# Rescheduling of shared and routed expert tiles, the xs scatter, the y loads and combines, and extra PE warm-up matmuls

A Trainium2 kernel in raw Bass, reviewed for correctness before it was run.

## The reference

~~~python
import numpy as np
import jax
import jax.numpy as jnp
def _softmax(x, axis=-1):
    return jax.nn.softmax(x, axis=axis)
def _gelu(x):
    return jax.nn.gelu(x, approximate=True)
def _silu(x):
    return jax.nn.silu(x)
def _sigmoid(x):
    return jax.nn.sigmoid(x)
def _layernorm(x, axis=-1, eps=1e-05):
    m = jnp.mean(x, axis=axis, keepdims=True)
    v = jnp.var(x, axis=axis, keepdims=True)
    return (x - m) / jnp.sqrt(v + eps)
def _scatter_add(tgt, idx, src, axis=0):
    return tgt.at[idx].add(src)
def _segment_sum(src, seg, n):
    return jax.ops.segment_sum(src, seg, n)
kernel_name = 'mk_prb_d1_jaxref_r8_d2275f'
def setup_inputs(seed: int=0):
    np.random.seed(seed)
    _w = jnp.asarray
    def _L0_attn_setup():
        import jax, jax.numpy as jnp
        import numpy as np
        B, S, E, H = (2, 256, 128, 8)
        DH = E // H
        F = DH // 2
        key = jax.random.key(seed)
        ks = jax.random.split(key, 7)
        sc = E ** (-0.5)
        return {'x': jax.random.normal(ks[0], (B, S, E), dtype=jnp.float32), 'Wq': jax.random.normal(ks[1], (E, E), dtype=jnp.float32) * sc, 'Wk': jax.random.normal(ks[2], (E, E), dtype=jnp.float32) * sc, 'Wv': jax.random.normal(ks[3], (E, E), dtype=jnp.float32) * sc, 'norm_w': jnp.ones((H, DH), dtype=jnp.float32), 'Wo': jax.random.normal(ks[4], (E, E), dtype=jnp.float32) * sc, 'bo': jnp.zeros((E,), dtype=jnp.float32), 'diff_weight': jnp.float32(0.2)}
    _L0_attn_in = _L0_attn_setup()
    def _L0_ffn_setup():
        import jax, jax.numpy as jnp
        import numpy as np
        D_MODEL, FF_DIM = (128, 256)
        N_SHARED, N_ROUTED, TOP_K = (1, 8, 2)
        BATCH, SEQ = (2, 256)
        key = jax.random.key(seed)
        ks = jax.random.split(key, 8)
        init = lambda k, shape: jax.random.normal(k, shape, jnp.float32) * 0.02
        x = jax.random.normal(ks[0], (BATCH, SEQ, D_MODEL), jnp.float32)
        Wg = init(ks[1], (D_MODEL, N_ROUTED))
        Ws1 = init(ks[2], (D_MODEL, FF_DIM))
        Ws3 = init(ks[3], (D_MODEL, FF_DIM))
        Ws2 = init(ks[4], (FF_DIM, D_MODEL))
        We1 = init(ks[5], (N_ROUTED, D_MODEL, FF_DIM))
        We3 = init(ks[6], (N_ROUTED, D_MODEL, FF_DIM))
        We2 = init(ks[7], (N_ROUTED, FF_DIM, D_MODEL))
        return {'x': x, 'Wg': Wg, 'Ws1': Ws1, 'Ws3': Ws3, 'Ws2': Ws2, 'We1': We1, 'We3': We3, 'We2': We2}
    _L0_ffn_in = _L0_ffn_setup()
    _d = {'L0_attn_x': _L0_attn_in['x'], 'L0_attn_Wq': _L0_attn_in['Wq'], 'L0_attn_Wk': _L0_attn_in['Wk'], 'L0_attn_Wv': _L0_attn_in['Wv'], 'L0_attn_norm_w': _L0_attn_in['norm_w'], 'L0_attn_Wo': _L0_attn_in['Wo'], 'L0_attn_bo': _L0_attn_in['bo'], 'L0_attn_diff_weight': _L0_attn_in['diff_weight'], 'L0_ffn_Wg': _L0_ffn_in['Wg'], 'L0_ffn_Ws1': _L0_ffn_in['Ws1'], 'L0_ffn_Ws3': _L0_ffn_in['Ws3'], 'L0_ffn_Ws2': _L0_ffn_in['Ws2'], 'L0_ffn_We1': _L0_ffn_in['We1'], 'L0_ffn_We3': _L0_ffn_in['We3'], 'L0_ffn_We2': _L0_ffn_in['We2']}
    _x0 = _d['L0_attn_x']
    _d['L0_attn_x'] = jax.random.normal(jax.random.fold_in(jax.random.key(seed), 1), (8, 512, 128), dtype=_x0.dtype)
    del _x0
    return _d
def reference(L0_attn_x, L0_attn_Wq, L0_attn_Wk, L0_attn_Wv, L0_attn_norm_w, L0_attn_Wo, L0_attn_bo, L0_attn_diff_weight, L0_ffn_Wg, L0_ffn_Ws1, L0_ffn_Ws3, L0_ffn_Ws2, L0_ffn_We1, L0_ffn_We3, L0_ffn_We2):
    def _L0_attn_ref(x, Wq, Wk, Wv, norm_w, Wo, bo, diff_weight):
        import jax, jax.numpy as jnp
        import numpy as np
        B, S, E, H = (2, 256, 128, 8)
        DH = E // H
        F = DH // 2
        b, s, e = x.shape
        qs = (x @ Wq.T).reshape(b, s, H, 2, F)
        ks_ = (x @ Wk.T).reshape(b, s, H, 2, F)
        vs = (x @ Wv.T).reshape(b, s, H, DH)
        scale = F ** (-0.5)
        scores = jnp.einsum('bqhif,bkhif->ibhqk', qs, ks_) * scale
        atts = jax.nn.softmax(scores, axis=-1)
        att = atts[0] - diff_weight * atts[1]
        o = jnp.einsum('bhqk,bkhe->bqhe', att, vs)
        eps = jnp.finfo(o.dtype).eps
        rms = jax.lax.rsqrt(jnp.mean(o * o, axis=(-2, -1), keepdims=True) + eps)
        normed = (o * rms * norm_w).reshape(b, s, e)
        return (normed @ Wo.T + bo) * (1.0 - diff_weight)
    def _L0_ffn_ref(x, Wg, Ws1, Ws3, Ws2, We1, We3, We2):
        import jax, jax.numpy as jnp
        import numpy as np
        D_MODEL, FF_DIM = (128, 256)
        N_SHARED, N_ROUTED, TOP_K = (1, 8, 2)
        BATCH, SEQ = (2, 256)
        B, S, d = x.shape
        E = Wg.shape[1]
        xf = x.reshape(-1, d)
        T = xf.shape[0]
        gates = jax.nn.sigmoid(xf @ Wg)
        vals, idx = jax.lax.top_k(gates, TOP_K)
        vals = vals / vals.sum(axis=-1, keepdims=True)
        w = jnp.zeros((T, E), x.dtype).at[jnp.arange(T)[:, None], idx].add(vals)
        shared = jax.nn.silu(xf @ Ws1) * (xf @ Ws3) @ Ws2
        h = jax.nn.silu(jnp.einsum('td,edf->tef', xf, We1)) * jnp.einsum('td,edf->tef', xf, We3)
        routed = jnp.einsum('tef,efd,te->td', h, We2, w)
        out = (shared + routed) / (N_SHARED + TOP_K)
        return out.reshape(B, S, d)
    x = L0_attn_x
    xn = _layernorm(x, axis=-1)
    x = x + _L0_attn_ref(xn, L0_attn_Wq, L0_attn_Wk, L0_attn_Wv, L0_attn_norm_w, L0_attn_Wo, L0_attn_bo, L0_attn_diff_weight) + _L0_ffn_ref(xn, L0_ffn_Wg, L0_ffn_Ws1, L0_ffn_Ws3, L0_ffn_Ws2, L0_ffn_We1, L0_ffn_We3, L0_ffn_We2)
    return x
_drawn_inputs = setup_inputs
def setup_inputs(seed=0):
    import zlib
    import numpy as np
    out = dict(_drawn_inputs(seed))
    spreads = {'L0_attn_norm_w': (1.0, 0.2), 'L0_attn_bo': (0.0, 0.1)}
    factors = {'L0_ffn_Wg': 8.0,
     'L0_ffn_Ws1': 8.0,
     'L0_ffn_Ws3': 8.0,
     'L0_ffn_Ws2': 8.0,
     'L0_ffn_We1': 8.0,
     'L0_ffn_We3': 8.0,
     'L0_ffn_We2': 8.0}
    for name, (base, spread) in spreads.items():
        noise = np.random.default_rng([zlib.crc32(name.encode()), seed]).standard_normal(out[name].shape)
        drawn = base * np.exp(spread * noise) if base else spread * noise
        out[name] = jnp.asarray(drawn.astype(out[name].dtype))
    for name, factor in factors.items():
        out[name] = (out[name] * factor).astype(out[name].dtype)
    return out
~~~

## The kernel before

This version passed the check below.

Parts that the change does not touch are left out, as marked.

~~~python
import concourse.bass as bass
from concourse import mybir
from contextlib import ExitStack
def differential_attention_moe_block(
    nc: bass.Bass,
    x_in: bass.AP,
    wqkv: bass.AP,
    wo: bass.AP,
    norm_w: bass.AP,
    bo: bass.AP,
    diff_weight: bass.AP,
    wgate: bass.AP,
    wexp: bass.AP,
    out: bass.AP,
):
    f32 = mybir.dt.float32
    f32r = mybir.dt.float32r
    bf16 = mybir.dt.bfloat16
    i32 = mybir.dt.int32
    ALU = mybir.AluOpType
    ACT = mybir.ActivationFunctionType
    AX = mybir.AxisListType.X
    BATCH, SEQ, D = x_in.shape
    P = 128
    H, DH, MAPS = 8, 16, 2
    FD = DH // MAPS
    HM = H * MAPS
    E = wgate.shape[1]
    FF = 256
    FC = FF // P
    TOPK, SHARED = 2, 1
    QT = SEQ // P
    NT = BATCH * QT
    PARTS, BAND, BANDS = 2, 32, 4
    STEP = PARTS * PARTS
    COLS = HM // BANDS
    HC = COLS // 2
    GROUPS = HM // 4
    QUADS = GROUPS * QT
    SLOTS = BATCH * QUADS
    SCALE = float(FD) ** -0.5
    LN_EPS, RMS_EPS = 1e-5, 2.0 ** -23
    VW, NP = 32, 12
    TOK = 256
    SH_TILES = BATCH * SEQ // TOK
    PIECES = BATCH * SEQ * TOPK // P + E
    RT_TILES = PIECES * P // TOK
    TILES = SH_TILES + RT_TILES
    ROWS = RT_TILES * TOK
    CMAX = BATCH * SEQ // P
    NW = 3
    POST = 7
    LEAD = 11
    RT_AT = [38 + 2 * r for r in range(RT_TILES)]
    SH_AT = [0, 2] + list(range(8, 36, 2))
    TILE_AT = sorted(SH_AT + RT_AT)
    LOAD_Y0 = RT_AT[-1] + 5
    COMBINE_AT = [SLOTS - LEAD + b for b in range(BATCH)]
    NORM_AT = [None, None] + [x - 13 for x in range(2, BATCH)]
    Z_AT = [-7, -3]
    PREFIX_AT = 4
    SCAT0 = 9
    FILLS, FILL_ROWS, FILL_EARLY = 12, 6, 6
    RING4 = 4 * (SLOTS - LEAD)
    W = D + 1
    NX = 4
    q_places, k_places = ((0, 1), (2, 3)), ((0, 2), (1, 3))
    TOKENS = BATCH * SEQ
    xs = nc.dram_tensor("xs", (ROWS, W), f32, kind="Internal").ap()
    yt = nc.dram_tensor("yt", (TOPK * TOKENS + P, D), f32, kind="Internal").ap()
    def tile_at(slot):
        return TILE_AT.index(slot) if slot in TILE_AT else None
    def routed(j):
        return RT_AT.index(TILE_AT[j]) if j is not None and TILE_AT[j] in RT_AT else None
    def shared(j):
        return SH_AT.index(TILE_AT[j]) if j is not None and TILE_AT[j] in SH_AT else None
    def tile_of(r):
        return TILE_AT.index(RT_AT[r])
    def weigh_at(slot):
        even = slot + 2 - slot % 2
        if slot % 2 == 0 or even >= SLOTS or tile_at(even) is not None:
            return even, 1
        return (even, 3) if even % 4 == 0 else (even + 1, 1)
    def rest(slot):
        return 3 if slot >= 0 and slot % 2 == 0 else 1
    def norm_at(slot):
        return NORM_AT.index(slot) if slot in NORM_AT else None
    ctx = ExitStack()
    with ctx:
        def sb(name, shape, dt=f32):
            return ctx.enter_context(nc.sbuf_tensor(name, shape, dt))
        def pb(name):
            return ctx.enter_context(nc.psum_tensor(name, [P, SEQ], f32))
        def sem(name):
            return ctx.enter_context(nc.semaphore(name))
        ident = sb("ident", [P, P])
        ident_b = sb("ident_b", [P, P], bf16)
        tri = sb("tri", [P, P])
        ones_w = sb("ones_w", [P, P])
# ... lines 100 to 171 left out
        S = [pb(f"S{i}") for i in range(2)]
        ST = [pb(f"ST{i}") for i in range(2)]
        O = pb("O")
        F = [pb(f"F{i}") for i in range(3)]
        def st_bank(n):
            return ST[n % 2] if n < RING4 or n % 4 < 2 else S[n % 2]
        def s_bank(n):
            return S[n % 2] if n >= 4 * LEAD else (S[0], S[1], ST[0], ST[1], O)[n % 5]
        s_x = [sem(f"x_loaded{b}") for b in range(BATCH)]
        s_wqkv, s_small, s_wsh = sem("wqkv_loaded"), sem("small_loaded"), sem("wsh_loaded")
# ... lines 182 to 186 left out
        s_wg0, s_zc, s_zt = sem("wg_zeroed"), sem("z_copied"), sem("z_turned")
        s_rt, s_pre, s_pc, s_sc = sem("route_steps"), sem("prefix_ready"), sem("prefix_copied"), sem("xs_scattered")
        s_q, s_k, s_v = sem("q_ready"), sem("k_ready"), sem("v_ready")
        s_q1, s_k1, s_qr, s_kr, s_vc = sem("q_hi"), sem("k_hi"), sem("q_lo"), sem("k_lo"), sem("v_copied")
        s_qf, s_kf = sem("q_full"), sem("k_full")
        s_lay = [sem("op_half0"), sem("op_half1")]
        s_s, s_mx, s_ms, s_mT, s_mc = sem("s_ready"), sem("max_done"), sem("max_parts"), sem("mT_ready"), sem("m_copied")
        s_ml = [sem("m_rows0"), sem("m_rows1")]
        s_st, s_p, s_av, s_oe = sem("st_ready"), sem("probs_ready"), sem("av_done"), sem("O_copied")
# ... lines 196 to 207 left out
        LN_A = 9
        R_HOT, R_IDX, R_LOAD, R_STEPS = 14, 33, 36, 41
        R_DVE = {n: n for n in range(14)} | {19: 24, 20: 25} | {n: n + 3 for n in range(29, 41)}
        R_POOL = {n: 4 if n < 19 else 6 for n in (14, 15, 16, 17, 18, 21, 22, 23, 24, 25, 26, 27, 28)}
# ... lines 212 to 216 left out
        def _(sp):
# ... lines 218 to 243 left out
            def load_tile(r):
# ... lines 245 to 251 left out
                if r == 0:
                    sp.wait_ge(s_sc, 16 * TOPK * NT)
                if r >= NX:
                    sp.wait_ge(s_ys[1], 16 * (r - NX + 1))
                sp.dma_start(xst[r % NX][:, :, :], xs[TOK * r:TOK * r + TOK, :].rearrange("(s p) d -> p s d", p=P)).then_inc(s_xl[r % NX], 16)
            def load_y(b):
                if b == 0:
                    sp.wait_ge(s_ys[1], 16 * RT_TILES)
                if b == BATCH // 2:
                    sp.wait_ge(s_s, 4 * QUADS * (BATCH - 1))
# ... lines 262 to 288 left out
            lay_q(0, 0)
            sp.wait_ge(s_kr, 1)
            lay_part(sp, 0, 0, slice(0, 64), kparts, kop, 1, k_places)
            lay_half(0, 1)
            sp.dma_start(wsh[:, :], wexp[E]).then_inc(s_wsh, 16)
            sp.wait_ge(s_pz, 1)
            sp.wait_ge(s_ids, 1)
            for n in range(FILL_EARLY):
                fill(n)
            for slot in range(-LEAD, SLOTS + POST):
                b, s = slot // QUADS, slot % QUADS
                if s == 0 and 1 <= b + 1 < BATCH:
                    if b >= 1:
                        sp.wait_ge(s_st, 4 * QUADS * b)
                    lay_half(b + 1, 1)
                if slot == -7:
                    lay_half(1, 0)
                if s == 13 and 2 <= b + 2 < BATCH:
                    if b >= 0:
                        sp.wait_ge(s_st, 4 * (QUADS * b + 8))
                    lay_half(b + 2, 0)
                if s == 7 and 0 <= b < BATCH:
                    lay_m(2 * b + 1)
                if s == 15 and 0 <= b + 1 < BATCH:
                    lay_m(2 * (b + 1))
                if 0 <= slot < FILLS - FILL_EARLY:
                    sp.wait_ge(s_st, 4 * slot + 1)
                    fill(FILL_EARLY + slot)
                r = routed(tile_at(slot + 3))
                if r is not None:
                    load_tile(r)
                if LOAD_Y0 <= slot < LOAD_Y0 + BATCH:
                    load_y(slot - LOAD_Y0)
                if slot - 1 in COMBINE_AT[:-1]:
                    store_out(COMBINE_AT.index(slot - 1))
            for h in range(2):
                store_last(h)
            sp.wait_ge(s_out, 16 * (BATCH + 1))
        def over(col, width):
            return col.unsqueeze(2).to_broadcast([col.shape[0], col.shape[1], width])
        @block.gpsimd
        def _(gp):
            G = nc.gpsimd
            G.memset(half[:, :], -0.5).then_inc(s_half, 1)
            G.memset(ident[:, :], 0.0).then_inc(s_id, 1)
            G.memset(ident_b[:, :], 0.0).then_inc(s_idb, 1)
            gp.wait_ge(s_id, 1)
            G.affine_select(out=ident[:, :], in_=ident[:, :], compare_op=ALU.not_equal, fill=1.0, base=0,
                            pattern=[[-1, P]], channel_multiplier=1).then_inc(s_id, 1)
            gp.wait_ge(s_idb, 1)
            G.affine_select(out=ident_b[:, :], in_=ident_b[:, :], compare_op=ALU.not_equal, fill=1.0, base=0,
                            pattern=[[-1, P]], channel_multiplier=1).then_inc(s_idb, 1)
            gp.wait_ge(s_half, 1)
            def ln_pow(b0, b1):
                gp.wait_ge(s_ln, LN_A * b1)
                at = slice(QT * b0, QT * b1)
                G.tensor_tensor(rstd[:, at], ve[:, at], half[:, 0:1].to_broadcast([P, QT * (b1 - b0)]), ALU.pow).then_inc(s_rstd, 1)
            def constants():
                gp.wait_ge(s_small, 16 * 5)
                G.tensor_scalar(omd[:, :], dw_col[:, :], -1.0, 1.0, ALU.mult, ALU.add).then_inc(s_const, 1)
                G.tensor_scalar(ndw[:, :], dw_col[:, :], -1.0, None, ALU.mult).then_inc(s_const, 1)
                gp.wait_ge(s_const, 2)
                G.tensor_tensor(wos[:, :], nw_col[:, :], omd[:, :], ALU.mult).then_inc(s_const, 1)
                G.tensor_scalar(bo_row[:, :], bo_row[:, :], omd[:, 0:1], None, ALU.mult).then_inc(s_const, 1)
                gp.wait_ge(s_const, 4)
# ... lines 354 to 360 left out
                gp.wait_ge(s_inv, n + 1)
                if n >= 2:
                    gp.wait_ge(s_un, 3 * (n - 1))
                odd = o_inv[n % 2][:, :, :].rearrange("p t (h i) -> p t h i", i=MAPS)[:, :, :, 1]
                G.tensor_scalar(odd, odd, ndw[:, 0:1], None, ALU.mult).then_inc(s_un, 1)
                gp.wait_ge(s_un, 3 * n + 1)
                G.tensor_tensor(o_sc[n % 2][:, :, :, :], o_all[n % 2][:, :, :, 0:DH],
                                o_inv[n % 2][:, :, :].unsqueeze(3).to_broadcast([P, QT, 4, DH]), ALU.mult).then_inc(s_un, 1)
                gp.wait_ge(s_un, 3 * n + 2)
                if g == 0 and b >= 2:
                    gp.wait_ge(s_nT, b - 1)
                    gp.wait_ge(s_ss, (QT + 1) * (b - 1))
                both = o_sc[n % 2][:, :, :, :].rearrange("p t (h i) e -> p t h i e", i=MAPS)
                G.tensor_tensor(o_n[b % 2][:, :, 2 * DH * g:2 * DH * (g + 1)].rearrange("p t (h e) -> p t h e", h=2),
                                both[:, :, :, 0, :], both[:, :, :, 1, :], ALU.add).then_inc(s_un, 1)
            def rms_pow(b):
                gp.wait_ge(s_ss, (QT + 1) * (b + 1))
                G.tensor_tensor(o_ss[:, 2, :], o_ss[:, 1, :], half[:, :], ALU.pow).then_inc(s_rms, 1)
            def row_ids(k):
                if k:
                    gp.wait_ge(s_sc, 16 * NT * k)
                G.iota(xn[:, :, D:W].bitcast(i32), pattern=[[P, NT], [0, 1]], base=TOKENS * k, channel_multiplier=1).then_inc(s_ids, 1)
            def scatter(n):
                k, i = n // NT, n % NT
                if n == 0:
                    gp.wait_ge(s_fill, 16 * FILLS)
                    gp.wait_ge(s_rt, R_IDX)
                    gp.wait_ge(s_xn, NT)
                if i == 0:
                    row_ids(k)
                    gp.wait_ge(s_ids, k + 2)
                G.indirect_dma_start(xs[:, :], bass.IndirectOffsetOnAxis(ap=slot_i[:, k, i:i + 1], axis=0),
                                     xn[:, i, :], None).then_inc(s_sc, 16)
            def scatter_y(r, i):
                if i == 0:
                    gp.wait_ge(s_yc, r + 1)
                    gp.wait_ge(s_xl[r % NX], 16 * (r // NX + 1))
                    if r:
                        gp.wait_ge(s_ys[1], 16 * r)
                else:
                    gp.wait_ge(s_ys[0], 16 * (r + 1))
                G.indirect_dma_start(yt[:, :], bass.IndirectOffsetOnAxis(ap=xst[r % NX][:, i, D:W].bitcast(i32), axis=0),
                                     ysb[r % 2][:, i, :], None).then_inc(s_ys[i], 16)
            def route(n):
                gp.wait_ge(s_rt, n)
                if n == 14:
                    gp.wait_ge(s_pc, 1)
                if 14 <= n < 19:
                    a, c, d = scan[(n - 14) % 2], scan[(n - 13) % 2], 1 << (n - 14)
                    G.tensor_tensor(c[:, NT:2 * NT, :], a[:, NT:2 * NT, :], a[:, NT - d:2 * NT - d, :], ALU.add).then_inc(s_rt, 1)
                if 21 <= n < 24:
                    a, c, d = ecnt[(n - 21) % 2], ecnt[(n - 20) % 2], 1 << (n - 21)
                    G.tensor_tensor(c[:, E:2 * E], a[:, E:2 * E], a[:, E - d:2 * E - d], ALU.add).then_inc(s_rt, 1)
                if n == 24:
                    G.tensor_scalar(ebase[:, :], ecnt[1][:, E - 1:2 * E - 1], float(P), None, ALU.mult).then_inc(s_rt, 1)
                if n == 25:
                    G.tensor_tensor(cand[:, :, :], scan[1][:, NT - 1:2 * NT - 1, :],
                                    ebase[:, :].unsqueeze(1).to_broadcast([P, NT, E]), ALU.add).then_inc(s_rt, 1)
                if n == 26:
                    G.tensor_tensor(cand[:, :, :], pre[:, :, :], cand[:, :, :], ALU.add).then_inc(s_rt, 1)
                if n == 27:
                    G.tensor_tensor(hot1[:, :, :], hot1[:, :, :], cand[:, :, :], ALU.mult).then_inc(s_rt, 1)
                if n == 28:
# ... lines 424 to 436 left out
            for i in range(2):
                G.memset(vop[i][:, :, :, DH:DH + 1], 1.0).then_inc(s_v0, 1)
            G.memset(xst[0][:, 0, 0:D], 0.0).then_inc(s_pz, 1)
            G.iota(xst[0][:, 0, D:W].bitcast(i32), pattern=[[0, 1]], base=TOPK * TOKENS, channel_multiplier=1).then_inc(s_ids, 1)
            G.iota(step128[:, :], pattern=[[P, CMAX]], base=0, channel_multiplier=0,
                   allow_small_or_imprecise_dtypes=True).then_inc(s_rset, 1)
            G.iota(jrow[:, :], pattern=[[1, PIECES]], base=0, channel_multiplier=0,
                   allow_small_or_imprecise_dtypes=True).then_inc(s_rset, 1)
            for i in range(2):
                G.memset(scan[i][:, 0:NT, :], 0.0).then_inc(s_rset, 1)
                G.memset(ecnt[i][:, 0:E], 0.0).then_inc(s_rset, 1)
            constants()
            for b in range(2, BATCH, 2):
                ln_pow(b, b + 2)
            gp.wait_ge(s_rset, 6)
            scat = 0
            for slot in range(-LEAD, SLOTS + POST):
                b, s = slot // QUADS, slot % QUADS
                x = slot + LEAD - 2
                if 0 <= x < BATCH:
                    add_bias(x)
                if s == 2 and 1 <= b < BATCH:
                    unpack(b - 1, 3)
                if s == (5 if b < BATCH else 3) and 1 <= b:
                    rms_pow(b - 1)
                if s in (6, 10, 14) and 0 <= b < BATCH:
                    unpack(b, (s - 6) // 4)
                for n in range(R_STEPS):
                    if R_POOL.get(n) == slot:
                        route(n)
                if slot >= SCAT0:
                    for i in range(2 + slot % 2):
                        if scat < TOPK * NT:
                            gp.wait_ge(s_mx, 4 * (slot + LEAD) + 1 + i)
                            scatter(scat)
                            scat += 1
                for i in (1, 0):
                    r = routed(tile_at(slot - 3 - i))
                    if r is not None:
                        scatter_y(r, i)
        @block.scalar
        def _(act):
            A = nc.scalar.activation
            def normalise(b):
                act.wait_ge(s_nb, b + 1 if b < 2 else b // 2 + 2)
                for i in range(QT * b, QT * b + QT):
                    A(xn[:, i, 0:D], base[:, i, :], ACT.Identity, bias=nbias[:, i:i + 1], scale=rstd[:, i:i + 1]).then_inc(s_xn, 1)
            def copy_xT(b):
                act.wait_ge(s_xT, b + 1)
                A(xT[:, b, :], (ST[1] if b == 1 else F[0])[:, :], ACT.Copy).then_inc(s_xTc, 1)
            def copy_q(b):
                act.wait_ge(s_q, b + 1)
                if b >= 1:
                    act.wait_ge(s_lay[0], 16 * 8 * b)
                    act.wait_ge(s_lay[1], 16 * 8 * b)
                bank = F[1 if b <= 1 else 2]
                A(qparts[:, 0, :], bank[:, :], ACT.Copy).then_inc(s_q1, 1)
                if b >= 1:
                    A(qparts[:, 1, :].bitcast(f32), bank[:, :], ACT.Copy).then_inc(s_qf, 1)
            def copy_k(b):
                act.wait_ge(s_k, b + 1)
                if b >= 1:
                    act.wait_ge(s_lay[0], 16 * 8 * b)
                    act.wait_ge(s_lay[1], 16 * 8 * b)
                A(kparts[:, 0, :], F[2][:, :], ACT.Copy).then_inc(s_k1, 1)
# ... lines 502 to 573 left out
            copy_v(0)
            for slot in range(-LEAD, SLOTS + POST):
                b, s = slot // QUADS, slot % QUADS
                r = routed(tile_at(slot - 2))
                if r is not None:
                    copy_y(r)
                for k in range(4):
                    if 0 <= slot < SLOTS:
                        exp_tile(slot, k)
                    j = tile_at(slot)
                    if j is not None and k == 3:
                        tanh_half(j)
                    if s % 4 == 0 and slot >= 4 and slot <= SLOTS and weigh_at(slot - 1) == (slot, k):
                        copy_O((slot - 4) // QUADS, (slot - 4) // 4 % GROUPS)
                    if k == rest(slot):
# ... lines 589 to 601 left out
                        x = norm_at(slot - 2)
                        if x is not None:
                            copy_xT(x)
                        x = norm_at(slot)
                        if x is not None:
                            normalise(x)
                        if s == 8 and 2 <= b + 2 < BATCH:
# ... lines 609 to 615 left out
                    if k == 3:
                        if slot in Z_AT:
                            copy_z(Z_AT.index(slot))
                        if slot - 1 in Z_AT:
                            gate_exp(Z_AT.index(slot - 1))
                        r = routed(tile_at(slot + 1))
                        if r is not None:
                            copy_xsT(r)
        @block.vector
        def _(dve):
            V = nc.vector
# ... lines 627 to 716 left out
            def row_max(slot, k):
# ... lines 718 to 720 left out
                if slot % 8 == 0 and k == 0 and slot >= 16:
                    dve.wait_ge(s_ms, 3 * (slot // 8 - 1))
                V.reduce_max(rowmax[hf][:, (k + 2) % BANDS, q // QT % HC, q % QT:q % QT + 1], s_bank(n)[:, :], AX).then_inc(s_mx, 1)
            def max_parts(n, i):
                hf = n % 2
                m = rowmax[hf][:, :, :, :].rearrange("p j c t -> p t j c")
                if i == 0:
                    dve.wait_ge(s_mx, 32 * (n + 1))
                    if n >= 2:
                        dve.wait_ge(s_mT, n - 1)
# ... lines 731 to 784 left out
            def add_proj(b):
# ... lines 786 to 790 left out
                for t in range(QT):
                    row = base[:, QT * b + t, :]
                    V.scalar_tensor_tensor(out=row, in0=F[1][:, t * P:(t + 1) * P], scalar=o_ss[:, 2, t:t + 1], in1=row,
                                           op0=ALU.mult, op1=ALU.add).then_inc(s_pd, 1)
            def combine(b):
                dve.wait_ge(s_g[b], 16 * TOPK)
                dve.wait_ge(s_rt, R_STEPS)
# ... lines 798 to 823 left out
            for slot in range(-LEAD, SLOTS + POST):
                b, s = slot // QUADS, slot % QUADS
                j = tile_at(slot - 2)
                i = shared(j)
                if i is not None:
                    add_shared(j, i)
                j = tile_at(slot - 1)
                if j is not None:
                    gate_u(j)
                for k in range(4):
                    if slot + LEAD < SLOTS:
                        row_max(slot + LEAD, k)
                    for n in range(R_STEPS):
                        if R_DVE.get(n) == 4 * slot + k:
                            route(n)
                    if j is not None and k == 1:
                        gate_hid(j)
                    at = slot + LEAD - (1 if slot >= 0 else 0)
                    n = at // 8 - 1
                    if at % 8 == 0 and 0 <= n < 2 * BATCH and k == (1 if slot >= 0 else 0):
                        for i in range(3):
                            max_parts(n, i)
                    if k == 1:
                        if s == 4 and 1 <= b < BATCH:
                            squares(b - 1)
                        if s == 8 and 1 <= b < BATCH:
                            add_proj(b - 1)
                        if slot == -LEAD:
                            ln_bias(5, 6, 8)
                        if slot == -8:
                            residue_q(1)
                            residue_k(1)
                        if s == 10 and 2 <= b + 2 < BATCH:
                            residue_q(b + 2)
                        if s == 12 and 2 <= b + 2 < BATCH:
                            residue_k(b + 2)
                    if k == 3:
                        if s == 1 and b >= 1:
                            inverse(b - 1, 3)
                        if s == 1 and b == BATCH:
                            unpack_last()
                        if s in (5, 9, 13) and 0 <= b < BATCH:
                            inverse(b, (s - 5) // 4)
                        if s == 2 and b == BATCH:
                            squares(b - 1)
                        if s == 4 and b == BATCH:
                            add_proj(b - 1)
                        if slot in COMBINE_AT:
                            combine(COMBINE_AT.index(slot))
        @block.tensor
        def _(pe):
            mm, tr = nc.tensor.matmul, nc.tensor.transpose
            free = [None, None, None]
            END = SLOTS + 1
            def claim(f, s_done, value):
                if free[f] is not None:
                    pe.wait_ge(*free[f])
                free[f] = (s_done, value)
                return F[f]
            def keep_busy(n):
                for _ in range(n):
                    mm(O[:, 0:P], ident_b[:, :], ident_b[:, :], start=True, stop=True)
            def do_xT(b):
                bank = ST[1] if b == 1 else claim(0, s_xTc, b + 1)
                pe.wait_ge(s_xn, QT * (b + 1))
                for t in range(QT):
                    last = tr(bank[:, t * P:(t + 1) * P], xn[:, QT * b + t, 0:D], ident[:, :])
                last.then_inc(s_xT, 1)
            def do_q(b):
                bank = claim(1, s_qr, 1) if b == 0 else claim(1 if b == 1 else 2, s_qf, b)
                pe.wait_ge(s_xTc, b + 1)
                mm(bank[:, :], wqkvT[:, 0, :], xT[:, b, :], start=True, stop=True).then_inc(s_q, 1)
            def do_k(b):
                bank = claim(2, s_kr, 1) if b == 0 else claim(2, s_kf, b)
                mm(bank[:, :], wqkvT[:, 1, :], xT[:, b, :], start=True, stop=True).then_inc(s_k, 1)
            def do_v(b):
                bank = claim(0 if b == 0 else 2, s_vc, b + 1)
                for t in range(QT):
                    last = mm(bank[:, t * P:(t + 1) * P], xT[:, b, t * P:(t + 1) * P], wqkvT[:, 2, :], start=True, stop=True)
                last.then_inc(s_v, 1)
            def do_z(g):
                bank = claim(1, s_zc, g + 1)
                pe.wait_ge(s_xTc, 4 * (g + 1))
                for j in range(4):
                    last = mm(bank[VW * j:VW * (j + 1), :], wg[:, :], xT[:, 4 * g + j, :], start=True, stop=True, tile_position=(0, VW * j))
                last.then_inc(s_z, 1)
            def turn_z(g):
                bank = claim(1, s_eg, g + 1)
                pe.wait_ge(s_zc, g + 1)
                for t in range(QT):
                    last = tr(bank[:, t * P:(t + 1) * P], nT[:, t * P:(t + 1) * P], ident[:, :])
                last.then_inc(s_zt, 1)
            def do_prefix():
# ... lines 917 to 919 left out
                h = hot[:, :, :].rearrange("p i e -> p (i e)")
                mm(bank[:, 0:NT * E], ones_w[:, :], h, start=True, stop=True)
                mm(bank[:, NT * E:2 * NT * E], tri[:, :], h, start=True, stop=True).then_inc(s_pre, 1)
            def do_mT(n):
                bank = claim(2, s_mc, n + 1)
# ... lines 925 to 942 left out
            def do_proj(b):
# ... lines 944 to 947 left out
                for t in range(QT):
                    last = mm(bank[:, t * P:(t + 1) * P], nT[:, t * P:(t + 1) * P], woT[:, :], start=True, stop=True)
                last.then_inc(s_pj, 1)
            def score_max(slot, k):
                n = 4 * slot + k
                b, q, hf = slot // QUADS, slot % QUADS, slot // 8 % 2
                if slot % 8 == 0 and k == 0:
                    pe.wait_ge(s_lay[hf], 16 * 8 * (b + 1))
                if n >= 4 * LEAD + 2:
                    pe.wait_ge(s_mx, n - 1)
                elif n >= 4 * LEAD:
                    pe.wait_ge(s_mx, n - 3)
                elif n >= 5:
                    pe.wait_ge(s_mx, n - 4)
                c, t, at = q // QT, q % QT, (k + 2) % BANDS * BAND
                mm(s_bank(n)[:, :], qop[b % 2][at:at + BAND, c, t * P:(t + 1) * P], kop[b % 2][at:at + BAND, c, :],
                   start=True, stop=True, tile_position=(at, 0)).then_inc(s_s, 1)
            def score_exp(slot, k):
                n = 4 * slot + k
# ... lines 967 to 973 left out
                elif n >= RING4 + 2:
                    pe.wait_ge(s_mx, 4 * SLOTS)
                elif n >= 2:
                    pe.wait_ge(s_p, n - 1)
                else:
                    pe.wait_ge(s_mx, 4 * LEAD - 1 + n)
                c, t, at = q // QT, q % QT, k * BAND
                mm(st_bank(n)[:, :], kop[b % 2][at:at + BAND, c, t * P:(t + 1) * P], qop[b % 2][at:at + BAND, c, :],
                   start=True, stop=False, tile_position=(at, 0))
            def subtract_max(slot, k):
                n, c, at = 4 * slot + k, slot % QUADS // QT, k * BAND
                mm(st_bank(n)[:, :], ones_r[at:at + PARTS, :], mop[at:at + PARTS, c, :],
                   start=False, stop=True, tile_position=(at, 0)).then_inc(s_st, 1)
            def weigh(slot):
                b, g, t = slot // QUADS, slot % QUADS // QT, slot % QT
# ... lines 989 to 992 left out
                for j in range(4):
                    n = 4 * slot + j
                    pe.wait_ge(s_p, n + 1)
                    last = mm(O[VW * j:VW * (j + 1), :], vop[b % 2][:, t, (4 * g + j) // MAPS, :], probs[:, n % NP, :],
                              start=(t == 0), stop=(t == QT - 1), tile_position=(0, VW * j))
                last.then_inc(s_av, 1)
            def weights(j, i):
                r = routed(j)
                return wsh if r is None else wrt[2 * (r % NW) + i]
            def tokens(j):
                r, i = routed(j), shared(j)
                if r is None:
                    return xT[:, i // 2, i % 2 * TOK:i % 2 * TOK + TOK]
                return xsT[r % 2][:, :]
# ... lines 1007 to 1012 left out
            def up(j, side):
                bank = claim(side, (s_u, s_hid)[side], j + 1)
                if side == 0:
                    if j == 0:
                        pe.wait_ge(s_wsh, 16)
                    r = routed(j)
                    if r is None:
                        pe.wait_ge(s_xTc, shared(j) // 2 + 1)
                    else:
                        pe.wait_ge(s_wl[r % NW], 32 * (r // NW + 1))
                        pe.wait_ge(s_xtc, r + 1)
                for c in range(FC):
                    at = side * FF + c * P
                    if routed(j) is None:
                        last = mm(bank[:, c * TOK:(c + 1) * TOK], wsh[:, at:at + P], tokens(j), start=True, stop=True)
                    else:
                        for i in range(2):
                            last = mm(bank[:, c * TOK + i * P:c * TOK + (i + 1) * P], weights(j, i)[:, at:at + P],
                                      tokens(j)[:, i * P:(i + 1) * P], start=True, stop=True)
                last.then_inc((s_h1, s_h3)[side], 1)
            def down(j):
                r = routed(j)
                if r is None:
                    bank = claim(2, s_ysh, shared(j) + 1)
                else:
                    bank = claim(2, s_yc, r + 1)
                pe.wait_ge(s_hid, j + 1)
                for i in range(2):
                    for c in range(FC):
                        last = mm(bank[:, i * P:(i + 1) * P], hid[j % 2][:, c, i * P:(i + 1) * P],
                                  weights(j, i)[:, 2 * FF + c * P:2 * FF + (c + 1) * P], start=(c == 0), stop=(c == FC - 1))
                last.then_inc(s_y, 1)
            def other(slot):
                b, s = slot // QUADS, slot % QUADS
                if s == 1 and b >= 1:
                    do_oT(b - 1, 3)
                if s == 3 and b >= 1:
                    do_nT(b - 1)
                if s in (5, 9, 13) and 0 <= b < BATCH:
                    do_oT(b, (s - 5) // 4)
                if s == 6 and 0 <= b < BATCH:
                    do_mT(2 * b + 1)
                if s == 14 and 0 <= b + 1 < BATCH:
                    do_mT(2 * (b + 1))
                if s == 8 and 2 <= b + 2 < BATCH:
                    do_q(b + 2)
                if s == 10 and 2 <= b + 2 < BATCH:
                    do_k(b + 2)
                if s == 12 and 1 <= b + 1 < BATCH:
                    do_v(b + 1)
            pe.wait_ge(s_idb, 2)
            keep_busy(115)
            pe.wait_ge(s_id, 2)
            do_xT(0)
            pe.wait_ge(s_wqkv, 16)
            do_q(0)
            do_k(0)
            do_xT(1)
            do_q(1)
            do_k(1)
            do_v(0)
            pe.wait_ge(s_small, 16 * 5)
            for slot in range(-LEAD, SLOTS + POST):
                b, s = slot // QUADS, slot % QUADS
                for k in range(4):
                    if slot < 0 and k == 0:
                        for i in range(4):
                            score_max(slot + LEAD, i)
                    if slot >= 0 and k % 2 == 1:
                        for i in (k - 1, k):
                            if slot < SLOTS:
                                score_exp(slot, i)
                        for i in (k - 1, k):
                            if slot + LEAD < SLOTS:
                                score_max(slot + LEAD, i)
                        for i in (k - 1, k):
                            if slot < SLOTS:
                                subtract_max(slot, i)
                    for i in (slot - 2, slot - 1):
                        if 0 <= i < SLOTS and weigh_at(i) == (slot, k):
                            weigh(i)
                    if k == 1:
                        if s == (8 if b < BATCH else 4) and b >= 1:
                            do_proj(b - 1)
                        if slot == PREFIX_AT:
                            do_prefix()
                    j = tile_at(slot)
                    if j is not None and k == 3:
                        up(j, 0)
                    j = tile_at(slot - 1)
                    if j is not None and k == 1:
                        up(j, 1)
                    if k == rest(slot):
                        x = norm_at(slot - 2)
                        if x is not None:
                            do_xT(x)
                        other(slot)
                        if slot == END:
                            keep_busy(28)
                        if slot == END + 2:
                            keep_busy(10)
                    if k == 3:
                        if slot in Z_AT:
                            do_z(Z_AT.index(slot))
                        if slot - 1 in Z_AT:
                            turn_z(Z_AT.index(slot - 1))
                        r = routed(tile_at(slot + 1))
                        if r is not None:
                            do_xsT(r)
                        j = tile_at(slot - 1)
                        if j is not None:
                            down(j)
def kernel(**inputs):
    import numpy as np
    import concourse.bacc as bacc
    from concourse.bass_utils import run_bass_kernel_spmd
    x = np.ascontiguousarray(inputs['L0_attn_x'])
    order = [0] * 128
    for h in range(8):
        for i in range(2):
            for f in range(8):
                order[h // 4 * 64 + ((h % 2 * 2 + i) * 8 + f) * 2 + h // 2 % 2] = h * 16 + i * 8 + f
    wq, wk, wv = [np.asarray(inputs[f'L0_attn_{n}']) for n in ('Wq', 'Wk', 'Wv')]
    wqkv = np.ascontiguousarray(np.stack([wq[order].T, wk[order].T, wv.T], axis=1))
    wo = np.ascontiguousarray(np.asarray(inputs['L0_attn_Wo']).T)
    w1 = np.concatenate([inputs['L0_ffn_We1'], inputs['L0_ffn_Ws1'][None]], axis=0)
    w3 = np.concatenate([inputs['L0_ffn_We3'], inputs['L0_ffn_Ws3'][None]], axis=0)
    w2 = np.concatenate([inputs['L0_ffn_We2'], inputs['L0_ffn_Ws2'][None]], axis=0)
    w2 = w2.reshape(9, 2, 128, 128).transpose(0, 2, 1, 3).reshape(9, 128, 256)
    wexp = np.ascontiguousarray(np.concatenate([w1, w3, w2], axis=2))
    laid = {'x': x, 'wqkv': wqkv, 'wo': wo, 'norm_w': inputs['L0_attn_norm_w'], 'bo': inputs['L0_attn_bo'],
            'diff_weight': np.asarray(inputs['L0_attn_diff_weight']).reshape(1), 'wg': inputs['L0_ffn_Wg'], 'wexp': wexp}
    nc = bacc.Bacc("TRN2", target_bir_lowering=False, num_devices=1)
    arrays, args = {}, []
    for name, value in laid.items():
        a = np.ascontiguousarray(value)
        arrays[f"in_{name}"] = a
        args.append(nc.dram_tensor(f"in_{name}", a.shape, mybir.dt.from_np(a.dtype), kind="ExternalInput").ap())
    args.append(nc.dram_tensor("out_x", x.shape, mybir.dt.float32, kind="ExternalOutput").ap())
# ... lines 1152 to 1155 left out
~~~

## The change

The change spreads the sixteen shared-expert tiles more thinly and moves three of them to the tail, so that TensorE has work while the routed results return from DRAM. The routed tiles start six slots later. The row scatter into `xs` is paced at two per slot, with a bounded number in flight. The y loads are issued in pairs and the combines follow them. Filler matmuls in idle PSUM banks keep the PE clock up.

~~~diff
--- before.py
+++ after.py
@@ -50,13 +50,13 @@
     CMAX = BATCH * SEQ // P
     NW = 3
     POST = 7
     LEAD = 11
-    RT_AT = [38 + 2 * r for r in range(RT_TILES)]
-    SH_AT = [0, 2] + list(range(8, 36, 2))
+    RT_AT = [44 + 2 * r for r in range(RT_TILES)]
+    SH_AT = [0, 2, 8, 10, 12, 14, 18, 20, 24, 26, 30, 34, 38, 116, 120, 124]
     TILE_AT = sorted(SH_AT + RT_AT)
     LOAD_Y0 = RT_AT[-1] + 5
-    COMBINE_AT = [SLOTS - LEAD + b for b in range(BATCH)]
+    COMBINE_AT = [LOAD_Y0 + 2 + b for b in range(BATCH - 1)] + [SLOTS - 1]
     NORM_AT = [None, None] + [x - 13 for x in range(2, BATCH)]
     Z_AT = [-7, -3]
     PREFIX_AT = 4
     SCAT0 = 9
@@ -316,11 +316,12 @@
                     fill(FILL_EARLY + slot)
                 r = routed(tile_at(slot + 3))
                 if r is not None:
                     load_tile(r)
-                if LOAD_Y0 <= slot < LOAD_Y0 + BATCH:
-                    load_y(slot - LOAD_Y0)
-                if slot - 1 in COMBINE_AT[:-1]:
+                if LOAD_Y0 <= slot < LOAD_Y0 + BATCH // 2:
+                    load_y(2 * (slot - LOAD_Y0))
+                    load_y(2 * (slot - LOAD_Y0) + 1)
+                if slot - 1 in COMBINE_AT:
                     store_out(COMBINE_AT.index(slot - 1))
             for h in range(2):
                 store_last(h)
             sp.wait_ge(s_out, 16 * (BATCH + 1))
@@ -388,8 +389,10 @@
                     gp.wait_ge(s_xn, NT)
                 if i == 0:
                     row_ids(k)
                     gp.wait_ge(s_ids, k + 2)
+                if n >= 2:
+                    gp.wait_ge(s_sc, 16 * (n - 1))
                 G.indirect_dma_start(xs[:, :], bass.IndirectOffsetOnAxis(ap=slot_i[:, k, i:i + 1], axis=0),
                                      xn[:, i, :], None).then_inc(s_sc, 16)
             def scatter_y(r, i):
                 if i == 0:
@@ -464,11 +467,11 @@
                 for n in range(R_STEPS):
                     if R_POOL.get(n) == slot:
                         route(n)
                 if slot >= SCAT0:
-                    for i in range(2 + slot % 2):
+                    for i in range(2):
                         if scat < TOPK * NT:
-                            gp.wait_ge(s_mx, 4 * (slot + LEAD) + 1 + i)
+                            gp.wait_ge(s_mx, 4 * (slot + LEAD) + 1 + 2 * i)
                             scatter(scat)
                             scat += 1
                 for i in (1, 0):
                     r = routed(tile_at(slot - 3 - i))
@@ -867,10 +870,11 @@
                         if s == 2 and b == BATCH:
                             squares(b - 1)
                         if s == 4 and b == BATCH:
                             add_proj(b - 1)
-                        if slot in COMBINE_AT:
-                            combine(COMBINE_AT.index(slot))
+                        for i in range(BATCH):
+                            if COMBINE_AT[i] == slot:
+                                combine(i)
         @block.tensor
         def _(pe):
             mm, tr = nc.tensor.matmul, nc.tensor.transpose
             free = [None, None, None]
@@ -879,11 +883,13 @@
                 if free[f] is not None:
                     pe.wait_ge(*free[f])
                 free[f] = (s_done, value)
                 return F[f]
-            def keep_busy(n):
+            def keep_busy(n, f=None):
+                if f is not None and free[f] is not None:
+                    pe.wait_ge(*free[f])
                 for _ in range(n):
-                    mm(O[:, 0:P], ident_b[:, :], ident_b[:, :], start=True, stop=True)
+                    mm((O if f is None else F[f])[:, 0:P], ident_b[:, :], ident_b[:, :], start=True, stop=True)
             def do_xT(b):
                 bank = ST[1] if b == 1 else claim(0, s_xTc, b + 1)
                 pe.wait_ge(s_xn, QT * (b + 1))
                 for t in range(QT):
@@ -1071,8 +1077,9 @@
             do_q(1)
             do_k(1)
             do_v(0)
             pe.wait_ge(s_small, 16 * 5)
+            keep_busy(40)
             for slot in range(-LEAD, SLOTS + POST):
                 b, s = slot // QUADS, slot % QUADS
                 for k in range(4):
                     if slot < 0 and k == 0:
@@ -1087,8 +1094,10 @@
                                 score_max(slot + LEAD, i)
                         for i in (k - 1, k):
                             if slot < SLOTS:
                                 subtract_max(slot, i)
+                    if k == 1 and RT_AT[-1] < slot < SLOTS and slot % 4 in (2, 3):
+                        keep_busy(6, 0)
                     for i in (slot - 2, slot - 1):
                         if 0 <= i < SLOTS and weigh_at(i) == (slot, k):
                             weigh(i)
                     if k == 1:
@@ -1106,8 +1115,10 @@
                         x = norm_at(slot - 2)
                         if x is not None:
                             do_xT(x)
                         other(slot)
+                        if slot == -1:
+                            keep_busy(28, 2)
                         if slot == END:
                             keep_busy(28)
                         if slot == END + 2:
                             keep_busy(10)
@@ -1115,8 +1126,10 @@
                         if slot in Z_AT:
                             do_z(Z_AT.index(slot))
                         if slot - 1 in Z_AT:
                             turn_z(Z_AT.index(slot - 1))
+                        if RT_AT[-1] < slot < SLOTS and slot % 4 in (2, 3):
+                            keep_busy(6, 0)
                         r = routed(tile_at(slot + 1))
                         if r is not None:
                             do_xsT(r)
                         j = tile_at(slot - 1)
~~~

## The check

The check is the build for the chip, then a run in the instruction-level simulator with its race detector on. The run must end, and the outputs must be finite and agree with the reference within bounds. The ways it can end:

A. it passes
B. a data race: two accesses to the same memory (SBUF, PSUM or DRAM) that nothing orders, a PSUM bank conflict among them
C. a semaphore race: a wait that different increments can meet, or an increment or clear that is not ordered with a wait and can change what the wait sees
D. deadlock or hang: instructions wait on each other for ever, whether the build finds the cycle, the simulator stops, or the run times out
E. NaN or inf turns up in an output or on the way
F. wrong values: finite, but they differ from the reference by more than the check allows
G. a read of memory that was never written or still holds another tile's data, or an access out of bounds
H. the build refuses the kernel: no space, an operand or instruction that the hardware rules do not allow, or a check of the builder such as low-precision accumulation
I. the chip stops the program with an error

## The review, before the run

With these shapes SLOTS=128, QUADS=16, RT_TILES=36 and LEAD=11.

**Tile tables.** `SH_AT` has 16 distinct entries. `RT_AT` runs 44..114 on even slots, with no overlap. The 64 scatters at two per slot from slot 9 finish being issued at slot 40. `load_tile(0)` runs at SP slot 41 and waits for the full `16 * TOPK * NT`. Safe.

**Combine and store.** `COMBINE_AT` is 121..127, then 127 again. The DVE loop runs `combine(6)` and `combine(7)` at 127. On SP, `index(127)` returns 6, so `store_out` covers 0..6 once each and `store_last` covers batch 7. The final `16 * (BATCH + 1)` still matches.

**Late shared tiles.** `add_shared` 13, 14 and 15 run at DVE slots 118, 122 and 126. `add_proj(6)` is at 120 and `add_proj(7)` at 132, so program order holds. Two hidden places matter:
- A `combine` that waits for all shared tiles from b=0 would hang at slot 121.
- If the second half of the y loads lands in storage shared with `xT`, the loads at SP slots 121–122 would race `up` at 120–125. `load_y` waits for `s_s` 448, reached at PE slot 100.

**weigh_at.** New tile-free even slots are 16, 22, 28, 32, 40 and 42. Multiples of four give `(even, 3)`, which `copy_O` matches at the same slot. The others give `(even + 1, 1)`, found by the `slot - 2` search. The old version already used both paths at 110–126. Safe.

**Filler matmuls.** `keep_busy(6, 0)` waits for `free[0]`. For the tail tiles that is `s_u`, raised at the start of the following DVE slot, before the filler runs. `keep_busy(28, 2)` at slot -1 should wait for `s_mc` ≥ 1 from `do_mT(0)` at slot -2. That copy does not need later PE work. `keep_busy(40)` writes O before its first score. No bank conflict or cycle found.

**scatter throttle (least trust).** The new line is `gp.wait_ge(s_sc, 16 * (n - 1))`, reached when scatters 0..n-1 have all been issued on one semaphore.
- Take n=5. The wait asks for 64 while up to 80 can arrive. The wait at n=4 guaranteed only 48, so scatters 3 and 4 may both be in flight.
- The missing 16 can come from scatter 3, from scatter 4, or from a mixture of their engine increments.
- The Trainium skill's "DMA: Bandwidth & Descriptors" says that a DMA's sixteen increments come from engines finishing independently. It adds that two in-flight DMAs sharing a semaphore can satisfy a wait meant for the first.
- Issue order on the Pool queue therefore does not decide which increments satisfy this wait.

Every visible older wait on a DMA semaphore avoids this. `row_ids` and `load_tile` wait for everything issued on `s_sc`. `scatter_y` alternates `s_ys[0]` and `s_ys[1]` with one DMA in flight. `s_xl`, `s_wl` and `s_g` are split by buffer. Full serialisation (`16 * n`), or two semaphores by parity, would be unambiguous.

No data depends on the throttle. Rewriting the row ids still waits for all 32 earlier scatters, so values should be right even if it passes early. The exposure is the detector's semaphore rule. It passes only if DMAs on the Pool queue are treated as completing in order.

**Other points.** The `s_mx` pacing waits reach at most `4 * (slot + LEAD) + 3`, which that DVE slot supplies. `load_y` pairs have per-batch `s_g`. SP reaches `lay_m(15)` before the y wait at slot 119. No dtype, shape or numeric path changes.

Chances: A 0.31, B 0.13, C 0.46, D 0.05, E 0.01, F 0.02, G 0.01, H 0.01, I 0.00.

Forecast: C

## The result

The version failed with a semaphore race.

~~~text
SemaphoreRace: Pool (I-1625) waits for semaphore $137 xs_scattered >= 16, which can be met by Pool (I-1611) (incremented it to 16) and also by Pool (I-1615) (incremented it to 32): on hardware the wait may pass after either.
~~~

## The repair

A later version passed the same check. Against the failing version:

~~~diff
--- before.py
+++ after.py
@@ -179,19 +179,19 @@
             return S[n % 2] if n >= 4 * LEAD else (S[0], S[1], ST[0], ST[1], O)[n % 5]
         s_x = [sem(f"x_loaded{b}") for b in range(BATCH)]
         s_wqkv, s_small, s_wsh = sem("wqkv_loaded"), sem("small_loaded"), sem("wsh_loaded")
         s_id, s_idb, s_const, s_half, s_wo = sem("ident_set"), sem("ident_b_set"), sem("const_steps"), sem("half_set"), sem("wo_scaled")
         s_ones, s_v0, s_tri = sem("ones_set"), sem("v_set"), sem("tri_set")
         s_pz, s_fill, s_rset = sem("zero_rows_set"), sem("xs_filled"), sem("route_consts")
         s_ln, s_rstd, s_nb, s_xn, s_bias = sem("ln_steps"), sem("rstd_ready"), sem("nbias_ready"), sem("xn_ready"), sem("bias_added")
         s_xT, s_xTc, s_z, s_eg = sem("xT_ready"), sem("xT_copied"), sem("z_ready"), sem("gate_exp")
         s_wg0, s_zc, s_zt = sem("wg_zeroed"), sem("z_copied"), sem("z_turned")
-        s_rt, s_pre, s_pc, s_sc = sem("route_steps"), sem("prefix_ready"), sem("prefix_copied"), sem("xs_scattered")
+        s_rt, s_pre, s_pc, s_sc = sem("route_steps"), sem("prefix_ready"), sem("prefix_copied"), [sem(f"xs_scattered{i}") for i in range(2)]
         s_q, s_k, s_v = sem("q_ready"), sem("k_ready"), sem("v_ready")
         s_q1, s_k1, s_qr, s_kr, s_vc = sem("q_hi"), sem("k_hi"), sem("q_lo"), sem("k_lo"), sem("v_copied")
         s_qf, s_kf = sem("q_full"), sem("k_full")
         s_lay = [sem("op_half0"), sem("op_half1")]
         s_s, s_mx, s_ms, s_mT, s_mc = sem("s_ready"), sem("max_done"), sem("max_parts"), sem("mT_ready"), sem("m_copied")
         s_ml = [sem("m_rows0"), sem("m_rows1")]
         s_st, s_p, s_av, s_oe = sem("st_ready"), sem("probs_ready"), sem("av_done"), sem("O_copied")
         s_ot, s_oc, s_inv, s_un = sem("oT_ready"), sem("o_all_ready"), sem("o_inv_ready"), sem("unpack_steps")
         s_ss, s_rms, s_nT, s_nc, s_pj, s_pd = sem("ss_steps"), sem("rms_ready"), sem("nT_ready"), sem("nT_copied"), sem("proj_ready"), sem("proj_added")
@@ -244,19 +244,20 @@
             def load_tile(r):
                 if r == 0:
                     sp.wait_ge(s_rt, R_LOAD)
                 if r >= NW:
                     sp.wait_ge(s_y, tile_of(r - NW) + 1)
                 for i in range(2):
                     e = sp.value_load(jidx[0:1, 2 * r + i:2 * r + i + 1], min_val=0, max_val=E - 1)
                     sp.dma_start(wrt[2 * (r % NW) + i][:, :], wexp[bass.ds(e, 1), :, :].rearrange("e p f -> (e p) f")).then_inc(s_wl[r % NW], 16)
                 if r == 0:
-                    sp.wait_ge(s_sc, 16 * TOPK * NT)
+                    for i in range(2):
+                        sp.wait_ge(s_sc[i], 16 * TOPK * NT // 2)
                 if r >= NX:
                     sp.wait_ge(s_ys[1], 16 * (r - NX + 1))
                 sp.dma_start(xst[r % NX][:, :, :], xs[TOK * r:TOK * r + TOK, :].rearrange("(s p) d -> p s d", p=P)).then_inc(s_xl[r % NX], 16)
             def load_y(b):
                 if b == 0:
                     sp.wait_ge(s_ys[1], 16 * RT_TILES)
                 if b == BATCH // 2:
                     sp.wait_ge(s_s, 4 * QUADS * (BATCH - 1))
                     sp.wait_ge(s_st, 4 * QUADS * (BATCH - 1))
@@ -373,33 +374,34 @@
                     gp.wait_ge(s_ss, (QT + 1) * (b - 1))
                 both = o_sc[n % 2][:, :, :, :].rearrange("p t (h i) e -> p t h i e", i=MAPS)
                 G.tensor_tensor(o_n[b % 2][:, :, 2 * DH * g:2 * DH * (g + 1)].rearrange("p t (h e) -> p t h e", h=2),
                                 both[:, :, :, 0, :], both[:, :, :, 1, :], ALU.add).then_inc(s_un, 1)
             def rms_pow(b):
                 gp.wait_ge(s_ss, (QT + 1) * (b + 1))
                 G.tensor_tensor(o_ss[:, 2, :], o_ss[:, 1, :], half[:, :], ALU.pow).then_inc(s_rms, 1)
             def row_ids(k):
                 if k:
-                    gp.wait_ge(s_sc, 16 * NT * k)
+                    for i in range(2):
+                        gp.wait_ge(s_sc[i], 16 * NT // 2 * k)
                 G.iota(xn[:, :, D:W].bitcast(i32), pattern=[[P, NT], [0, 1]], base=TOKENS * k, channel_multiplier=1).then_inc(s_ids, 1)
             def scatter(n):
                 k, i = n // NT, n % NT
                 if n == 0:
                     gp.wait_ge(s_fill, 16 * FILLS)
                     gp.wait_ge(s_rt, R_IDX)
                     gp.wait_ge(s_xn, NT)
                 if i == 0:
                     row_ids(k)
                     gp.wait_ge(s_ids, k + 2)
                 if n >= 2:
-                    gp.wait_ge(s_sc, 16 * (n - 1))
+                    gp.wait_ge(s_sc[n % 2], 16 * (n // 2))
                 G.indirect_dma_start(xs[:, :], bass.IndirectOffsetOnAxis(ap=slot_i[:, k, i:i + 1], axis=0),
-                                     xn[:, i, :], None).then_inc(s_sc, 16)
+                                     xn[:, i, :], None).then_inc(s_sc[n % 2], 16)
             def scatter_y(r, i):
                 if i == 0:
                     gp.wait_ge(s_yc, r + 1)
                     gp.wait_ge(s_xl[r % NX], 16 * (r // NX + 1))
                     if r:
                         gp.wait_ge(s_ys[1], 16 * r)
                 else:
                     gp.wait_ge(s_ys[0], 16 * (r + 1))
                 G.indirect_dma_start(yt[:, :], bass.IndirectOffsetOnAxis(ap=xst[r % NX][:, i, D:W].bitcast(i32), axis=0),
~~~

## Why

**The fault.** The change added these two lines to `scatter(n)`:

`if n >= 2:`
`gp.wait_ge(s_sc, 16 * (n - 1))`

They stand in front of an `indirect_dma_start` that ends in `.then_inc(s_sc, 16)`. All 64 scatters increment the single semaphore `s_sc`. When the wait for scatter n is reached, n scatters have been issued, so up to 16n increments are due. The wait asks for 16 fewer. The shortfall is meant to belong to scatter n-1, but nothing in the code says so.

**How the message comes about.** Scatters 0 and 1 are issued at slot 9 by `for i in range(2):`. Scatter 2 follows at slot 10 and waits for `16 * (2 - 1)` = 16. The other waits on `s_sc` ask for different values:
- later throttle waits ask for 32 and up;
- `row_ids(1)` asks for 16 · 32 = 512;
- `load_tile(0)` asks for 1024.

So the Pool wait for "xs_scattered >= 16" is the one at n = 2. The two instructions that can meet it are scatters 0 and 1, the only ones issued by then. The tool counts them to 16 and 32. Nothing orders their completions, and the `s_mx` waits between them only pace the issue. Either one can satisfy the wait. The later waits have the same form, except that at n = 32 and 33 the value is already covered by the wait for 512 in `row_ids(1)`.

The version before had no such throttle. Its two waits on `s_sc` each asked for the full total issued up to that point, so only one set of increments could meet them.

**The repair.** `s_sc` becomes two semaphores, and scatter n uses `s_sc[n % 2]` for both its increment and its wait, `gp.wait_ge(s_sc[n % 2], 16 * (n // 2))`. Exactly n // 2 earlier scatters share that parity, so the wait asks for every increment issued on its semaphore. At n = 2 only scatter 0 is on `s_sc[0]`. At n = 3 only scatter 1 is on `s_sc[1]`.

This cures the fault. The wait now proves that scatter n-2 has landed, while scatter n-1 may still be in flight, which is the depth the old line aimed at.

The changes in `row_ids` and `load_tile` follow from the split:
- `16 * NT // 2 * k` is 256 per semaphore, or 16 scatters of each parity;
- `16 * TOPK * NT // 2` is 512 per semaphore, or 32 of each parity.

The first still means that all 32 earlier scatters have landed, the second that all 64 have.

The repair touches nothing else. The new `SH_AT`, `RT_AT` and `COMBINE_AT`, the paired `load_y`, and the `keep_busy` fillers all stay, and the later version passed, so none of them fails this check. No run shows full serialisation with `16 * n` on one semaphore; that variant is not run.

**Not settled.** Nothing shows whether the failing version's values would have been right, because the run stopped at the race.

## On a chip

On a chip the throttle could pass on a mixture of increments from several scatters, since the Trainium skill's "DMA: Bandwidth & Descriptors" says each DMA's sixteen increments come from engines that finish independently, and more scatters than intended could then be in flight. In the code shown no data hangs on this wait, because `row_ids` and `load_tile` still wait for the full totals, so wrong values are not expected from it. Whether the extra depth harms the Pool queue on a chip is not shown.

## The review in hindsight

The review was right, in both the letter and the place. The deciding step was to set the value waited for against the number issued: "The wait asks for 64 while up to 80 can arrive." It then refused issue order as an argument: "Issue order on the Pool queue therefore does not decide which increments satisfy this wait." Comparing the line with the older DMA waits it could see, which ask for everything outstanding, keep one DMA in flight or split by buffer, made the odd one stand out. Its suggestion of "two semaphores by parity" is the repair that passed.

One flaw is real but small. The example uses n=5 and says the missing 16 come from scatter 3, scatter 4 or a mixture. That treats scatters 0 to 2 as finished because the wait at n=4 gave 48. That wait has the same ambiguity, so 48 does not prove it. The clean case is n=2, the first wait, with only two scatters in play, and it is the one the tool reported.

The review left two hidden places open, a `combine` that might wait for all shared tiles and y loads that might share storage with `xT`. The repaired version keeps both schedules and passed, so neither fails this check.

## What to carry to other kernels

When a change adds a throttle on DMAs, compare each wait value with the total increments that can have been issued on that semaphore before the wait passes. If the wait asks for less than the total and no earlier wait already covers its value, check which DMAs in flight could supply the difference: sharing an issuing queue does not order their completions. The repair here allows two DMAs in flight by alternating between two semaphores; in any such rotation, check that the wait in front of each DMA asks for everything issued on its own semaphore. After such a split, recompute every other wait on the old semaphore, as `row_ids` and `load_tile` were here.
